# A change to a kernel

A Trainium2 kernel in raw Bass. Each change is traced through the code before it is run; then its result is given, and at the end why.

## The inputs

From the reference program:

~~~python
kernel_name = 'mk_adj_preln_d4_adj_r2_824bf8'
~~~

The reference program's inputs, by name, type and shape:

~~~text
x: float32 [4096, 128]
adj: int32 [4096, 4096]
L1_gnn_Wq: float32 [128, 128]
L1_gnn_Wk: float32 [128, 128]
L1_gnn_Wv: float32 [128, 128]
L1_gnn_W1: float32 [128, 128]
L1_gnn_b1: float32 [128]
L1_gnn_W2: float32 [128, 128]
L1_gnn_b2: float32 [128]
L2_gnn_W: float32 [4, 128]
L2_gnn_b: float32 [4]
L3_gnn_W: float32 [128, 128]
L3_gnn_a: float32 [256, 1]
~~~

## The kernel

This version passes the check below. Parts that the changes do not touch are left out, as marked.

~~~python
from contextlib import ExitStack, contextmanager
import concourse.bass as bass
from concourse import mybir
F32 = mybir.dt.float32
BF16 = mybir.dt.bfloat16
I32 = mybir.dt.int32
U32 = mybir.dt.uint32
ALU = mybir.AluOpType
ACT = mybir.ActivationFunctionType
AX = mybir.AxisListType
P = 128
LN_EPS = 1e-5
# ... lines 13 to 15 left out
HEADS = 4
LAYERS = 4
SLOTS = 24
# ... lines 19 to 25 stand in the diff
    eng.wait_ge(sem, value)
    eng.sem_inc(passed, 1)
class Chain:
    def __init__(self, eng, sem):
        self.eng, self.sem, self.n, self.steps = eng, sem, 0, 0
    def __call__(self, ins, passed=None):
        ins.then_inc(self.sem, 1)
        self.n = self.n + 1
        self.steps += 1
        if passed is None:
# ... lines 36 to 41 stand in the diff
        with self.eng.Fori(first, first + count) as i:
            self.n = start + (i - first) * steps
            yield i
        self.n = start + count * steps
        assert self.steps - seen == steps, (self.steps - seen, steps)
# ... lines 47 to 73 stand in the diff
    CH = N // 512
    Q = N // 1024
    x_rows = x.rearrange("(t p) d -> p t d", p=P)
    out_rows = out.rearrange("(t p) d -> p t d", p=P)
    with ExitStack() as ctx:
        def sb(name, shape, dt=F32):
            return ctx.enter_context(nc.sbuf_tensor(name, shape, dt))
        def pb(name, shape):
            return ctx.enter_context(nc.psum_tensor(name, shape, F32))
        def sem(name):
            return ctx.enter_context(nc.semaphore(name))
# ... lines 85 to 92 left out
        w_v1 = sb("w_v1", [P, D])
        w_a = sb("w_a", [P, 2])
        w_a2 = sb("w_a2", [P, P])
# ... lines 96 to 103 stand in the diff
        mean, gap, var = sb("mean", [P, T]), sb("gap", [P, T]), sb("var", [P, T])
        std, rstd, shift = sb("std", [P, T]), sb("rstd", [P, T]), sb("shift", [P, T])
        h_tile = sb("h_tile", [P, D])
# ... lines 107 to 114 left out
        adj_bufs = sb("adj_bufs", [P, 3, N], I32)
        work = sb("work", [P, 3, N])
        adj_tile = adj_bufs[:, 0, :]
        scores = work[:, 0, :]
        probs = work[:, 1, :]
        mask_b = work[:, 2, 0:N // 2].bitcast(BF16)
        chunk_a = sb("chunk_a", [P, 1024])
# ... lines 122 to 139 stand in the diff
        C = SLOTS + 1
        CT = C * T
        degree = sb("degree", [P, T])
        class_iota = work[:, 0, 0:CT]
        onehot = work[:, 0, CT:2 * CT]
        run_sum = [work[:, 0, 2 * CT:3 * CT], work[:, 0, 3 * CT:4 * CT]]
        class_total = work[:, 0, 4 * CT:5 * CT]
        filled = work[:, 1, 0:T * SLOTS]
# ... lines 148 to 151 left out
        place_u = sb("place_u", [P, T], U32)
        W3R = D + 1
        gathered = [work[:, 0, :], work[:, 1, :]]
        weighted = work[:, 2, :]
# ... lines 156 to 162 stand in the diff
        w0_rows = sb("w0_rows", [P, D])
        table_pad = sb("table_pad", [1, W3R])
        eps_col = sb("eps_col", [P, 1])
        slots_s = sb("slots_s", [P, 2, SLOTS], U32)
        node_s = sb("node_s", [P, 2, 1], U32)
        score_s = sb("score_s", [P, 2, SLOTS])
        prob_s = sb("prob_s", [P, 2, SLOTS])
# ... lines 170 to 175 left out
        sum_s = sb("sum_s", [P, 2, D])
# ... lines 177 to 179 left out
        rstd_s = sb("rstd_s", [P, 2, 1])
        shift_s = sb("shift_s", [P, 2, 1])
        h_s = sb("h_s", [P, 2, W3R])
# ... lines 183 to 189 stand in the diff
        ps_big = pb("ps_big", [P, 4, 512])
        ps_t = pb("ps_t", [P, 512])
# ... lines 192 to 197 stand in the diff
        ident_zeroed = sem("ident_zeroed")
        ident_ready = sem("ident_ready")
        wT_ready = sem("wT_ready")
# ... lines 201 to 203 left out
        dve_step = sem("dve_step")
        out_done = sem("out_done")
        def sems(name, *layers):
            return {layer: sem(f"{name}{layer}") for layer in layers or range(LAYERS)}
# ... lines 208 to 242 left out
        pads_in = sem("pads_in")
        scan_in = [sem("scan_in_even"), sem("scan_in_odd")]
        keys_made = sem("keys_made")
        squares_done = sem("squares_done")
# ... lines 247 to 250 left out
        rows_scattered = sem("rows_scattered")
        rows_sorted = sem("rows_sorted")
# ... lines 253 to 255 left out
        table0_in = sem("table0_in")
        slots_in = [sem(f"slots_in{b}") for b in range(2)]
        gather_in = [sem(f"gather_in{b}") for b in range(2)]
        gather_used = sem("gather_used")
# ... lines 260 to 273 left out
        table0_ready = sem("table0_ready")
        pad_row_ready = sem("pad_row_ready")
        node_zeroed = sem("node_zeroed")
        node_ready = sem("node_ready")
        iota_ready = sem("iota_ready")
        classes_ready = sem("classes_ready")
# ... lines 280 to 285 stand in the diff
        heads = [0, 1, HEADS, 1]
        @block.sync
        def _(sp):
            sp.dma_start(xs, x_rows).then_inc(x_in, 16)
            for dst, src in ((wq, Wq), (wk, Wk), (wv, Wv), (w1, W1), (w2, W2), (w3, W3)):
                sp.dma_start(dst[:, :], src).then_inc(weights_in, 16)
            for c in range(2):
                sp.dma_start(a_cols[:, c:c + 1], a3[c * D:(c + 1) * D, :]).then_inc(weights_in, 16)
            sp.dma_start(b1_col[:, :], b1.rearrange("(p o) -> p o", o=1)).then_inc(weights_in, 16)
            sp.dma_start(b2_rows[:, :], b2.partition_broadcast(P)).then_inc(weights_in, 16)
            sp.dma_start(head_cols[:, :], W2h.rearrange("k d -> d k"), allow_slow_non_contiguous=True).then_inc(weights_in, 16)
            sp.dma_start(head_bias[:, :], b2h.partition_broadcast(P)).then_inc(weights_in, 16)
# ... lines 298 to 329 stand in the diff
                sp.dma_start(xs, x_rows).then_inc(x_again, 16)
                for layer in range(LAYERS):
                    if layer:
                        sp.wait_ge(adj_free, layer * T)
                    sp.dma_start(adj_tile, adj[0:P, :]).then_inc(adj_in, 16)
                    with sp.Fori(1, T) as t:
                        sp.wait_ge(adj_free, layer * T + t)
                        sp.dma_start(adj_tile, adj[bass.ds(t * P, P), :]).then_inc(adj_in, 16)
                sp.wait_ge(x_updated, LAYERS * T)
                sp.dma_start(out_rows, xs).then_inc(out_done, 16)
                sp.wait_ge(out_done, 16)
            sp.wait_ge(flag_ready, 1)
# ... lines 342 to 347 left out
        def _(pool):
# ... lines 349 to 353 left out
            for m in (ident, ident_b):
                pool.affine_select(out=m[:, :], in_=m[:, :], compare_op=ALU.not_equal, fill=1.0, base=0,
                                   pattern=[[-1, P]], channel_multiplier=1).then_inc(ident_ready, 1)
            pool.memset(weight_squares[:, :], 0.0).then_inc(consts_ready, 1)
            pool.memset(minus_half[:, :], -0.5).then_inc(consts_ready, 1)
            pool.memset(eps_col[:, :], LN_EPS).then_inc(consts_ready, 1)
            pool.memset(bad_cols[:, :], 0.0).then_inc(consts_ready, 1)
            pool.affine_select(out=before_b[:, :], in_=ones_b[:, :], compare_op=ALU.is_gt, fill=0.0, base=0,
                               pattern=[[1, P]], channel_multiplier=-1).then_inc(consts_ready, 1)
            pool.iota(iota_n, [[1, N]], base=1, channel_multiplier=0,
                      allow_small_or_imprecise_dtypes=True).then_inc(iota_ready, 1)
# ... lines 365 to 371 stand in the diff
            pool.wait_ge(node_ready, 1)
            pool.wait_ge(places_ready, 1)
            for t in range(T):
                pool.indirect_dma_start(sorted_rows, bass.IndirectOffsetOnAxis(ap=place_u[:, t:t + 1], axis=0),
                                        rows[:, t, :], None).then_inc(rows_scattered, 16)
# ... lines 377 to 386 stand in the diff
                    def scatter(t, b):
                        wait_alone(pool, ready, t + 1, pool_passed)
                        last = layer == LAYERS - 1
# ... lines 390 to 406 stand in the diff
            bad = pool.value_load(bad_flag[0:1, 0:1])
            with pool.If(bad > 0):
# ... lines 409 to 412 left out
        def _(pe):
# ... lines 414 to 505 left out
            def sparse():
                for layer in range(LAYERS):
# ... lines 508 to 549 left out
                                      stop=True).then_inc(row_q_ready[layer], 1)
                    def body(t, b, half, slots, done):
                        finish_first(t, b)
# ... lines 553 to 559 stand in the diff
            with pe.If(bad > 0):
                dense()
# ... lines 562 to 564 left out
        def _(act):
            def row_tile(a, t):
                return a[:, bass.ds(t, 1), :].rearrange("p o d -> p (o d)")
# ... lines 568 to 570 left out
            def normalise(layer):
# ... lines 572 to 574 left out
                with act.Fori(0, T) as t:
                    act.wait_ge(h_stored[layer], t + 1)
                    if layer:
                        act.activation(h_tile[:, :], row_tile(xs, t), ACT.Relu, bias=shift[:, bass.ds(t, 1)],
                                       scale=rstd[:, bass.ds(t, 1)]).then_inc(h_ready[layer], 1)
                    else:
                        act.activation(h_tile[:, :], row_tile(hs, t), ACT.Copy).then_inc(h_ready[layer], 1)
            def finish(layer, n):
                if layer == 1:
                    act.wait_ge(hid_ready[layer], n + 1)
                    act.activation(hid_tile[:, :], ps_f[:, 0:P], ACT.Relu, bias=b1_col[:, :]).then_inc(hid_copied[layer], 1)
# ... lines 586 to 599 left out
            for i, (w, columns) in enumerate(((wq, D), (wk, D), (w3, D), (a_cols, 2), (head_cols, HEADS), (head_bias, HEADS))):
                act.activation(hT[:, i * D:i * D + columns], w[:, 0:columns], ACT.Square,
# ... lines 602 to 604 left out
            with act.Fori(0, T) as t:
                act.activation(row_tile(hs, t), row_tile(xs, t), ACT.Relu, bias=shift[:, bass.ds(t, 1)],
                               scale=rstd[:, bass.ds(t, 1)]).then_inc(table0_ready, 1)
# ... lines 608 to 614 stand in the diff
                normalise(0)
                for layer in range(1, LAYERS):
                    normalise(layer)
                    with act.Fori(0, T) as t:
                        attend(layer, t, scores, probs)
                        finish(layer, t)
            def sparse():
                for layer in range(LAYERS):
# ... lines 623 to 646 left out
                    def row_deviation(t, b):
# ... lines 648 to 650 left out
                        act.activation(std_s[:, b, :], mv_s[:, b, 1:2], ACT.Sqrt,
                                       bias=eps_col[:, :]).then_inc(row_std_ready[layer], 1)
                    def body(t, b, half, slots, done):
                        first = isinstance(t, int) and t == 0
                        if layer:
                            act.wait_ge(sparse_scores[layer], t + 1)
                            act.activation(prob_s[:, b, 0:slots], score_s[:, b, 0:slots], ACT.Exp, bias=negmax_s[:, b, :],
                                           accum_out=denom_s[:, b, :]).then_inc(sparse_probs[layer], 1)
                        if not first:
                            row_deviation(t - 1, 1 - b)
                        if layer in (1, 3):
                            act.wait_ge(uT_ready[layer], t + 1)
                            act.activation(uT_s[:, b, :], ps_uT[:, 0:P], ACT.Copy).then_inc(uT_copied[layer], 1)
                        if not first:
                            row_h(t - 1, 1 - b)
                        if layer == 1:
                            act.wait_ge(hid_ready[layer], t + 1)
                            act.activation(hid_s[:, b, :], ps_hid[:, 0:P], ACT.Relu,
                                           bias=b1_col[:, :]).then_inc(hid_copied[layer], 1)
# ... lines 670 to 676 stand in the diff
            bad = act.value_load(bad_flag[0:1, 0:1])
            with act.If(bad > 0):
                dense()
# ... lines 680 to 682 left out
        def _(dve):
            step = Chain(dve, dve_step)
            def row_tile(a, t):
                return a[:, bass.ds(t, 1), :].rearrange("p o d -> p (o d)")
# ... lines 687 to 693 left out
            dve.tensor_scalar(w_a2[:, :], ones[:, :], w_a[:, 1:2], None, ALU.mult).then_inc(products_copied, 1)
# ... lines 695 to 703 left out
            def layer_stats(layer):
# ... lines 705 to 711 left out
                dve.tensor_scalar(var[:, :], var[:, :], 1.0 / D, LN_EPS, ALU.mult, ALU.add).then_inc(var_ready[layer], 1)
                dve.wait_ge(std_ready[layer], 1)
                step(dve.reciprocal(rstd[:, :], std[:, :]))
                dve.scalar_tensor_tensor(out=shift[:, :], in0=mean[:, :], scalar=-0.5, in1=rstd[:, :],
                                         op0=ALU.mult, op1=ALU.mult).then_inc(norm_ready[layer], 1)
            def row_stats():
                with dve.Fori(0, T) as t:
                    dve.bn_stats(row_tile(stats, t), row_tile(xs, t)).then_inc(dve_step, 1)
                step.n = step.n + T
                dve.wait_ge(dve_step, step.n)
            def normalise(layer):
# ... lines 723 to 725 left out
                dve.sem_inc(h_stored[layer], 1)
                with dve.Fori(0, T) as t:
# ... lines 728 to 730 left out
                    dve.tensor_copy(hT[:, bass.ds(t * P, P)], ps_t[:, 0:P]).then_inc(h_stored[layer], 1)
                    dve.wait_ge(h_stored[layer], t + 2)
            def finish(layer, n, x_tile):
                if layer == 2:
                    dve.scalar_tensor_tensor(out=x_tile, in0=u_tile[:, :], scalar=rdenom[:, :], in1=x_tile,
                                             op0=ALU.mult, op1=ALU.add).then_inc(x_updated, 1)
                    dve.wait_ge(x_updated, layer * T + n + 1)
                    return
                dve.tensor_scalar(u_tile[:, :], u_tile[:, :], rdenom[:, :], None, ALU.mult).then_inc(u_ready[layer], 1)
# ... lines 740 to 742 left out
                if layer == 1:
                    step(dve.tensor_tensor(sum_tile[:, :], ps_e[:, 0:D], b2_rows[:, :], ALU.add))
                    dve.scalar_tensor_tensor(out=x_tile, in0=sum_tile[:, :], scalar=0.0, in1=x_tile,
                                             op0=ALU.max, op1=ALU.add).then_inc(x_updated, 1)
                else:
                    dve.tensor_scalar(sum_tile[:, :], ps_f[:, 0:D], 0.0, None, ALU.min).then_inc(elu_in[layer], 1)
                    dve.wait_ge(elu_exp[layer], n + 1)
                    step(dve.tensor_scalar(hid_tile[:, :], hid_tile[:, :], -1.0, None, ALU.add))
                    step(dve.scalar_tensor_tensor(out=sum_tile[:, :], in0=ps_f[:, 0:D], scalar=0.0,
# ... lines 752 to 789 stand in the diff
                                       degree[:, :].unsqueeze(1).to_broadcast([P, C, T]), ALU.is_equal))
                dve.tensor_copy(onehot_b[:, :], onehot).then_inc(onehot_ready, 1)
# ... lines 792 to 795 left out
                while reach < CT:
                    dst = run_sum[n % 2]
                    dve.tensor_copy(dst[:, 0:reach], src[:, 0:reach])
                    step(dve.tensor_tensor(dst[:, reach:], src[:, reach:], src[:, 0:CT - reach], ALU.add))
                    src, n, reach = dst, n + 1, 2 * reach
                step(dve.tensor_tensor(src, src, class_total, ALU.subtract))
                step(dve.tensor_tensor(src.rearrange("p (a b) -> p a b", a=2), src.rearrange("p (a b) -> p a b", a=2),
                                       ps_big[:, 0:2, 0:h2], ALU.add))
                step(dve.tensor_tensor(src, src, onehot, ALU.mult))
# ... lines 805 to 817 stand in the diff
                for i, ((first, slots), end) in enumerate(zip(RUNS, ends)):
                    step(dve.tensor_reduce(bad_cols[:, 7 + i:8 + i], full[:, first:end, slots], AX.X, ALU.max))
                step(dve.tensor_reduce(bad_cols[:, 7 + len(RUNS):8 + len(RUNS)], no_nbr[:, 0:T - 1], AX.X, ALU.max))
                step(dve.tensor_scalar(bad_cols[:, :], bad_cols[:, :], 0.0, None, ALU.is_gt))
                dve.tensor_reduce(bad_col[:, :], bad_cols[:, :], AX.X, ALU.add).then_inc(bad_ready, 1)
                dve.wait_ge(bad_summed, 1)
                dve.tensor_copy(bad_flag[:, :], ps_f[:, 0:1]).then_inc(flag_ready, 1)
            def dense_scores(layer, t):
                hT_tile = hT[:, bass.ds(t * P, P)]
                banks = CH * heads[layer]
                if layer == 1:
# ... lines 829 to 832 left out
                    for c in range(CH):
                        part = scores[:, c * 512:(c + 1) * 512]
                        dve.wait_ge(banks_ready[layer], t * banks + c + 1)
                        dve.tensor_tensor(part, part, ps_big[:, c % 2, :], ALU.add).then_inc(banks_used[layer], 1)
                    dve.wait_ge(banks_used[layer], (t + 1) * banks + 2)
                if layer == 2:
                    for k in range(HEADS):
                        ins = dve.tensor_scalar(queries[:, k, :], hT_tile, head_cols[:, k:k + 1], None, ALU.mult)
                    ins.then_inc(lhs_ready[layer], 1)
# ... lines 842 to 846 left out
                    for i in range(banks):
                        c, k = divmod(i, HEADS)
                        part = scores[:, c * 512:(c + 1) * 512]
                        dve.wait_ge(banks_ready[layer], t * banks + i + 1)
                        dve.tensor_scalar(chunk_b[:, :], ps_big[:, i % 2, :], head_bias[:, k:k + 1], None,
                                          ALU.add).then_inc(banks_used[layer], 1)
# ... lines 853 to 859 left out
                if layer == 3:
# ... lines 861 to 866 left out
                    for c in range(CH):
                        part = scores[:, c * 512:(c + 1) * 512]
                        dve.wait_ge(banks_ready[layer], t * banks + c + 1)
                        dve.tensor_scalar(chunk_b[:, :], ps_big[:, c % 2, :], f1_col[:, :], None,
                                          ALU.add).then_inc(banks_used[layer], 1)
# ... lines 872 to 877 left out
            def dense():
                dve.wait_ge(x_again, 16)
                normalise(0)
                dve.sem_inc(quarters_used, 2)
                with step.loop(T, P * Q) as t:
                    dve.wait_ge(adj_in, 16 * (t + 1))
                    dve.tensor_scalar(mask_b, adj_tile, 0.0, None, ALU.not_equal).then_inc(mask_ready, 1)
                    dve.wait_ge(mask_ready, t + 1)
                    dve.sem_inc(adj_free, 1)
                    with step.loop(P, Q) as r:
                        for q in range(Q):
                            dve.wait_ge(quarters_ready, (t * P + r) * Q + q + 1)
                            dve.tensor_tensor(chunk_a[:, :],
                                              ps_big[:, 2 * (q % 2):2 * (q % 2) + 2, :].rearrange("p a b -> p (a b)"),
                                              hT[:, q * 1024:(q + 1) * 1024], ALU.mult).then_inc(quarters_used, 1)
                            dve.wait_ge(quarters_used, (t * P + r) * Q + q + 3)
                            step(dve.tensor_reduce(quarter_max[:, q:q + 1], chunk_a[:, :], AX.X, ALU.max))
                        dve.tensor_reduce(maxT[:, bass.ds(r, 1)], quarter_max[:, :], AX.X, ALU.max).then_inc(row_max_taken, 1)
                        dve.wait_ge(row_max_taken, t * P + r + 1)
                    dve.sem_inc(maxT_ready, 1)
                    dve.wait_ge(max_ready, t + 1)
                    dve.tensor_tensor(row_tile(xs, t), row_tile(xs, t), ps_t[:, 0:P], ALU.add).then_inc(x_updated, 1)
# ... lines 900 to 902 left out
                for layer in range(1, LAYERS):
                    normalise(layer)
                    dve.sem_inc(banks_used[layer], 2)
                    with step.loop(T, STEPS[layer] + FINISH[layer] + 1) as t:
                        dense_scores(layer, t)
                        step(dve.tensor_reduce(max_col[:, :], scores, AX.X, ALU.max))
                        dve.tensor_scalar(negmax[:, :], max_col[:, :], -1.0, None, ALU.mult).then_inc(rowmax_ready[layer], 1)
                        dve.sem_inc(adj_free, 1)
                        dve.wait_ge(probs_ready[layer], t + 1)
                        step(dve.reciprocal(rdenom[:, :], denom[:, :]))
                        dve.wait_ge(pv_done[layer], (t + 1) * CH)
                        dve.tensor_copy(u_tile[:, :], ps_acc[:, 0:D]).then_inc(u_copied[layer], 1)
# ... lines 915 to 921 stand in the diff
                    if layer == 1:
                        dve.wait_ge(lhs_product[layer], 1)
                        dve.tensor_copy(queries[:, 0, :], ps_t[:, 0:P]).then_inc(lhs_ready[layer], 1)
                        dve.sem_inc(banks_used[layer], 2)
                        for c in range(CH):
                            dve.wait_ge(banks_ready[layer], c + 1)
                            dve.tensor_scalar(zero_scores[:, c * 512:(c + 1) * 512], ps_big[:, c % 2, :], -NEG_BIG, None,
                                              ALU.add).then_inc(banks_used[layer], 1)
# ... lines 930 to 935 left out
                        dve.tensor_scalar(zero_row[:, :], ps_acc[:, 0:D], rdenom[:, :], None, ALU.mult)\
                            .then_inc(zero_ready, 1)
                        dve.wait_ge(zero_ready, 1)
                    if layer >= 2:
                        dve.wait_ge(rowT_ready[layer - 1], T)
                        step(dve.tensor_scalar(zero_row[:, :], ps_acc[:, 0:D], 1.0 / N, None, ALU.mult))
                    def gathered_rows(b, slots):
# ... lines 943 to 953 stand in the diff
                        if layer < 3:
                            w = weighted[:, 0:slots * D].rearrange("p (k d) -> p k d", d=D)
                            step(dve.tensor_tensor(w, g, q_rows[:, bass.ds(t, 1), :].to_broadcast([P, slots, D]), ALU.mult))
                            step(dve.tensor_reduce(sc, w, AX.X, ALU.add))
                            if layer == 2:
                                step(dve.tensor_scalar(tmp, sc, head_bias[:, 0:1], None, ALU.add))
                        else:
                            step(dve.tensor_scalar(tmp, g[:, :, D], f1_rows[:, bass.ds(t, 1)], None, ALU.add))
# ... lines 962 to 964 left out
                        dve.tensor_reduce(negmax_s[:, b, :], sc, AX.X, ALU.max, negate=True).then_inc(sparse_scores[layer], 1)
                    def weigh(t, b, slots):
# ... lines 967 to 972 left out
                        dve.tensor_tensor(w, g, prob_s[:, b, 0:slots].unsqueeze(2).to_broadcast([P, slots, D]), ALU.mult)\
                            .then_inc(gather_used, 1)
                        dve.wait_ge(gather_used, t + 1 + layer * T)
                        step(dve.tensor_reduce(sum_s[:, b, :], w.rearrange("p k d -> p d k"), AX.X, ALU.add))
                        step(dve.tensor_scalar(sum_s[:, b, :], sum_s[:, b, :], rdenom_s[:, b, :], None, ALU.mult))
                        dve.scalar_tensor_tensor(out=u_s[:, b, :], in0=zero_row[:, :], scalar=no_nbr[:, bass.ds(t, 1)],
                                                 in1=sum_s[:, b, :], op0=ALU.mult, op1=ALU.add).then_inc(u_ready[layer], 1)
                    def update(t, b, before_it):
                        x_tile = row_tile(xs, t)
                        delta = ps_delta[:, 0:D]
                        if layer == 1:
                            dve.wait_ge(delta_ready[layer], t + 1)
                            step(dve.tensor_tensor(sum_s[:, b, :], delta, b2_rows[:, :], ALU.add))
                            step(dve.scalar_tensor_tensor(out=x_tile, in0=sum_s[:, b, :], scalar=0.0, in1=x_tile,
                                                          op0=ALU.max, op1=ALU.add), dve_passed)
                        if layer == 2:
                            dve.wait_ge(u_ready[layer], t + 1)
                            step(dve.tensor_tensor(x_tile, x_tile, u_s[:, b, :], ALU.add), dve_passed)
                        if layer == 3:
                            dve.wait_ge(elu_exp[layer], t + 1)
                            step(dve.tensor_scalar(hid_s[:, b, :], hid_s[:, b, :], 1.0, -1.0, ALU.min, ALU.add))
                            step(dve.scalar_tensor_tensor(out=sum_s[:, b, :], in0=delta, scalar=0.0, in1=hid_s[:, b, :],
# ... lines 995 to 1001 stand in the diff
                        dve.bn_aggr(mv_s[:, b, :], bn_s[:, b, :]).then_inc(bn_ready[layer], 1)
                    def norm(t, b, before_it):
                        if following == LAYERS:
# ... lines 1005 to 1009 left out
                        dve.tensor_copy(node_s[:, b, :], node_of(t))
# ... lines 1011 to 1013 left out
                    def node_of(t):
                        return rows[:, bass.ds(t, 1), W_NODE:W_NODE + 1].rearrange("p o k -> p (o k)")
                    def prepare(t, b):
                        if following == 1:
# ... lines 1018 to 1020 left out
                            dve.tensor_copy(hT[:, bass.ds(t * P, P)], ps_hT[:, 0:P]).then_inc(row_used[layer], 1)
# ... lines 1022 to 1025 left out
                    def body(t, b, half, slots, done):
                        first = isinstance(t, int) and t == 0
                        score(t, b, slots, done)
                        before_it = half if b == 0 else half
                        if b == 0:
                            before_it = half - 1
                        if not first:
                            update(t - 1, 1 - b, before_it)
                        weigh(t, b, slots)
# ... lines 1035 to 1042 stand in the diff
            row_stats()
            layer_stats(0)
            find_neighbours()
# ... lines 1046 to 1075 left out
~~~

## The check

Each version is built for the chip and then run in the instruction-level simulator with its race detector on. The run must end, and the outputs must be finite and agree with the reference within bounds. A version can fail by a data race, a semaphore race, a deadlock, NaN or inf, wrong values, a read of memory that it has not written, or a refusal by the build. The simulator fills memory that was never written with NaN and refuses most reads of bytes that still belong to an earlier tile.

## Change 1, to the kernel above

~~~diff
--- before.py
+++ after.py
@@ -19,7 +19,8 @@
 GROUP = 512
 TOP = 8
 PAD_BIAS = -1.0e30
-RUNS = [(0, 23), (1, 15), (2, 13), (4, 12), (8, 10), (16, 8), (20, 7), (24, 6)]
+RUNS = [(0, 23), (1, 15), (2, 13), (4, 12), (6, 11), (8, 10), (10, 9), (16, 8), (20, 7), (24, 6), (28, 5)]
+EARLY = 10
 W_NODE = SLOTS
 W_X = 32
 def wait_alone(eng, sem, value, passed):
@@ -36,6 +37,11 @@
             self.eng.wait_ge(self.sem, self.n)
         else:
             wait_alone(self.eng, self.sem, self.n, passed)
+    def mark(self, ins):
+        ins.then_inc(self.sem, 1)
+        self.n = self.n + 1
+        self.steps += 1
+        return self.n
     @contextmanager
     def loop(self, count, steps, first=0):
         start, seen = self.n, self.steps
@@ -47,27 +53,36 @@
         self.steps = seen + count * steps
 def later(t):
     return not (isinstance(t, int) and t < 2)
-def over_tiles(body, loop, tiles):
-    total = [0, 0]
+def slots_in_layer(slots, layer):
+    return max(slots - EARLY, 0) if layer == 0 else slots
+def over_tiles(body, loop, tiles, layer):
+    total = slots_before(layer, tiles)
     ends = [first for first, _ in RUNS[1:]] + [tiles]
-    for (first, slots), end in zip(RUNS, ends):
+    for (first, all_slots), end in zip(RUNS, ends):
+        slots = slots_in_layer(all_slots, layer)
         if end - first <= 2:
             for t in range(first, end):
                 total[t % 2] += slots
                 body(t, t % 2, t // 2, slots, total[t % 2])
             continue
-        with loop((end - first) // 2, first // 2) as half:
+        with loop((end - first) // 2, first // 2, slots) as half:
             for b in range(2):
-                body(2 * half + b, b, half, slots, (half - (first // 2 - 1)) * slots + total[b])
+                done = (half - (first // 2 - 1)) * slots + total[b] if slots else total[b]
+                body(2 * half + b, b, half, slots, done)
         for b in range(2):
             total[b] += (end - first) // 2 * slots
-def slots_of(tiles):
+def slots_before(layer, tiles):
     total = [0, 0]
     ends = [first for first, _ in RUNS[1:]] + [tiles]
-    for (first, slots), end in zip(RUNS, ends):
-        for t in range(first, end):
-            total[t % 2] += slots
+    for earlier in range(layer):
+        for (first, slots), end in zip(RUNS, ends):
+            for t in range(first, end):
+                total[t % 2] += slots_in_layer(slots, earlier)
     return total
+def loads_before(layer, tiles):
+    ends = [first for first, _ in RUNS[1:]] + [tiles]
+    return sum(t % 2 == 0 for earlier in range(layer) for (first, slots), end in zip(RUNS, ends)
+               for t in range(first, end) if slots_in_layer(slots, earlier))
 def build(nc, x, adj, Wq, Wk, Wv, W1, b1, W2, b2, W2h, b2h, W3, a3, out):
     N, D = x.shape
     T = N // P
@@ -96,8 +111,9 @@
         ones = sb("ones", [P, P])
         ident = sb("ident", [P, P])
         ident_b = sb("ident_b", [P, P], BF16)
-        rows = sb("rows", [P, T, W_X + D], U32)
-        xs = rows[:, :, W_X:].bitcast(F32)
+        rows = sb("rows", [P, T, W_X + 2 * D], U32)
+        xs = rows[:, :, W_X:W_X + D].bitcast(F32)
+        early_max = rows[:, :, W_X + D:].bitcast(F32)
         hs = sb("hs", [P, T, D])
         hT = sb("hT", [P, N])
         stats = sb("stats", [P, T, 6])
@@ -122,18 +138,20 @@
         chunk_b = sb("chunk_b", [P, 512])
         pT = sb("pT", [P, 2, 512])
         queries = sb("queries", [P, HEADS, P])
+        key = work[:, 0, :]
+        early_rows = work[:, 1, 0:2 * EARLY * D].rearrange("p (b k d) -> p b k d", b=2, d=D)
+        early_slots = sb("early_slots", [P, 2, SLOTS], U32)
         G8 = N // GROUP * TOP
         iota_n = work[:, 2, :]
         cand = sb("cand", [P, 2, 2, G8])
         top24 = sb("top24", [P, 2, SLOTS])
-        keys = sb("keys", [P, T, SLOTS])
+        pad_bias = sb("pad_bias", [P, T, SLOTS])
         group_full = sb("group_full", [P, T])
         square_sums = sb("square_sums", [P, T])
         weight_squares = sb("weight_squares", [P, 8])
         totals = sb("totals", [P, 8])
-        square_out = sb("square_out", [P, N], BF16)
         minus_half = sb("minus_half", [P, 1])
-        bad_cols = sb("bad_cols", [P, 16])
+        bad_cols = sb("bad_cols", [P, 8 + len(RUNS)])
         bad_col = sb("bad_col", [P, 1])
         bad_flag = sb("bad_flag", [P, 1], I32)
         small = sb("small", [P, 4])
@@ -156,7 +174,6 @@
         q_rows = adj_bufs[:, 2, :].bitcast(F32).rearrange("p (t d) -> p t d", d=D)
         zero_scores = adj_bufs[:, 0, :].bitcast(F32)
         zero_probs = adj_bufs[:, 1, :].bitcast(F32)
-        pad_bias = keys
         no_nbr = sb("no_nbr", [P, T])
         f1_rows = sb("f1_rows", [P, T])
         zero_row = sb("zero_row", [P, D])
@@ -183,7 +200,7 @@
         hT_s = sb("hT_s", [P, 2, P])
         widths = [D, D, D, W3R]
         tables = [nc.dram_tensor(f"table{layer}", (N + 1, widths[layer]), F32).ap() for layer in range(LAYERS)]
-        sorted_rows = nc.dram_tensor("sorted_rows", (N, W_X + D), U32).ap()
+        sorted_rows = nc.dram_tensor("sorted_rows", (N, W_X + 2 * D), U32).ap()
         f1_col = sb("f1_col", [P, 1])
         quarter_max = sb("quarter_max", [P, Q])
         maxT = sb("maxT", [P, P])
@@ -192,6 +209,7 @@
         ps_acc = pb("ps_acc", [P, 512])
         ps_e = pb("ps_e", [P, 512])
         ps_f = pb("ps_f", [P, 512])
+        square_out = hT[:, N // 2:].bitcast(BF16)
         ps_uT, ps_hid, ps_delta, ps_hT = (ps_big[:, i, :] for i in range(4))
         x_in = sem("x_in")
         weights_in = sem("weights_in")
@@ -280,6 +298,9 @@
         scan_done = sem("scan_done")
         dve_passed = sem("dve_passed")
         pool_passed = sem("pool_passed")
+        early_found = sem("early_found")
+        early_in = [sem(f"early_in{b}") for b in range(2)]
+        early_used = sem("early_used")
         final_ready = sems("final_ready", 3)
         block = ctx.enter_context(nc.Block())
         WEIGHTS = 16 * 13
@@ -298,32 +319,33 @@
             sp.dma_start(w0_rows[:, :], W2h[0, :].partition_broadcast(P)).then_inc(weights_in, 16)
             for b in range(2):
                 sp.dma_start(adj_bufs[:, b, :], adj[b * P:(b + 1) * P, :]).then_inc(scan_in[b], 16)
+            sp.wait_ge(table0_ready, T)
+            sp.dma_start(tables[0][1:N + 1, :].rearrange("(t p) d -> p t d", p=P), hs[:, :, :]).then_inc(table0_in, 16)
+            sp.wait_ge(pad_row_ready, 1)
+            for layer in range(LAYERS):
+                sp.dma_start(tables[layer][0:1, :], table_pad[:, 0:widths[layer]]).then_inc(pads_in, 16)
             with sp.Fori(1, T // 2) as half:
                 for b in range(2):
                     sp.wait_ge(keys_made, 2 * half + b - 1)
                     sp.wait_ge(squares_done, 2 * half + b - 1)
                     sp.dma_start(adj_bufs[:, b, :], adj[bass.ds((2 * half + b) * P, P), :]).then_inc(scan_in[b], 16)
-            sp.wait_ge(table0_ready, T)
-            sp.dma_start(tables[0][0:N, :].rearrange("(t p) d -> p t d", p=P), hs[:, :, :]).then_inc(table0_in, 16)
-            sp.wait_ge(pad_row_ready, 1)
-            for layer in range(LAYERS):
-                sp.dma_start(tables[layer][N:N + 1, :], table_pad[:, 0:widths[layer]]).then_inc(pads_in, 16)
             sp.wait_ge(rows_scattered, 16 * T)
             sp.dma_start(rows[:, :, :], sorted_rows.rearrange("(t p) w -> p t w", p=P)).then_inc(rows_sorted, 16)
             sp.wait_ge(table0_in, 16)
             sp.wait_ge(pads_in, 16 * LAYERS)
             def sparse():
-                all_slots = slots_of(T)
                 for layer in range(LAYERS):
                     def body(t, b, half, slots, done):
+                        if not slots:
+                            return
                         if not later(t):
                             if layer:
-                                sp.wait_ge(gather_in[b], 16 * layer * all_slots[b])
+                                sp.wait_ge(gather_in[b], 16 * slots_before(layer, T)[b])
                         else:
-                            sp.wait_ge(gather_in[b], 16 * (done - slots + layer * all_slots[b]))
+                            sp.wait_ge(gather_in[b], 16 * (done - slots))
                         sp.dma_start(slots_s[:, b, :], rows[:, bass.ds(t, 1), 0:SLOTS].rearrange("p o k -> p (o k)"))\
                             .then_inc(slots_in[b], 16)
-                    over_tiles(body, lambda count, first: sp.Fori(first, first + count), T)
+                    over_tiles(body, lambda count, first, slots: sp.Fori(first, first + count), T, layer)
                 for b in range(2):
                     sp.wait_ge(scattered[b], 16 * LAYERS * (T // 2))
             def dense():
@@ -365,7 +387,17 @@
             pool.memset(table_pad[:, :], 0.0).then_inc(pad_row_ready, 1)
             pool.memset(rows[:, :, SLOTS:W_X], 0).then_inc(node_zeroed, 1)
             pool.wait_ge(node_zeroed, 1)
-            pool.iota(rows[:, :, W_NODE:W_NODE + 1], [[P, T], [0, 1]], base=0, channel_multiplier=1).then_inc(node_ready, 1)
+            pool.iota(rows[:, :, W_NODE:W_NODE + 1], [[P, T], [0, 1]], base=1, channel_multiplier=1).then_inc(node_ready, 1)
+            pool.wait_ge(table0_in, 16)
+            pool.wait_ge(pads_in, 16 * LAYERS)
+            with pool.Fori(0, T // 2) as half:
+                for b in range(2):
+                    pool.wait_ge(early_used, 2 * half + b + 1)
+                    wait_alone(pool, early_found, 2 * half + b + 1, pool_passed)
+                    for k in range(EARLY):
+                        pool.indirect_dma_start(early_rows[:, b, k, :], None, tables[0],
+                                                bass.IndirectOffsetOnAxis(ap=early_slots[:, b, k:k + 1], axis=0))\
+                            .then_inc(early_in[b], 16)
             pool.wait_ge(scan_done, 1)
             pool.iota(class_iota.rearrange("p (c t) -> p c t", t=T), [[-1, C], [0, T]], base=SLOTS,
                       channel_multiplier=0, allow_small_or_imprecise_dtypes=True).then_inc(classes_ready, 1)
@@ -377,10 +409,7 @@
             def sparse():
                 for layer in range(LAYERS):
                     width = widths[layer]
-                    pool.wait_ge(pads_in, 16 * LAYERS)
-                    if layer == 0:
-                        pool.wait_ge(table0_in, 16)
-                    else:
+                    if layer:
                         for b in range(2):
                             pool.wait_ge(scattered[b], 16 * layer * (T // 2))
                     ready = {0: row_ready, 1: row_ready, 2: q_copied, 3: final_ready}[layer][layer]
@@ -390,17 +419,19 @@
                         dst, columns = (out, D) if last else (tables[layer + 1], widths[layer + 1])
                         pool.indirect_dma_start(dst, bass.IndirectOffsetOnAxis(ap=node_s[:, b, :], axis=0),
                                                 h_s[:, b, 0:columns], None).then_inc(scattered[b], 16)
+                    first_slot = EARLY if layer == 0 else 0
                     def body(t, b, half, slots, done):
                         if later(t):
                             pool.wait_ge(gather_used, t - 1 + layer * T)
-                        wait_alone(pool, slots_in[b], 16 * (half + 1 + layer * (T // 2)), pool_passed)
-                        for k in range(slots):
-                            pool.indirect_dma_start(gathered[b][:, k * width:(k + 1) * width], None, tables[layer],
+                        if slots:
+                            wait_alone(pool, slots_in[b], 16 * (half + 1 + loads_before(layer, T)), pool_passed)
+                        for k in range(first_slot, first_slot + slots):
+                            pool.indirect_dma_start(gathered[b][:, (k - first_slot) * width:(k - first_slot + 1) * width], None, tables[layer],
                                                     bass.IndirectOffsetOnAxis(ap=slots_s[:, b, k:k + 1], axis=0))\
                                 .then_inc(gather_in[b], 16)
                         if later(t):
                             scatter(t - 2, b)
-                    over_tiles(body, lambda count, first: pool.Fori(first, first + count), T)
+                    over_tiles(body, lambda count, first, slots: pool.Fori(first, first + count), T, layer)
                     scatter(T - 2, 0)
                     scatter(T - 1, 1)
             pool.wait_ge(flag_ready, 1)
@@ -553,7 +584,7 @@
                         if not (isinstance(t, int) and t == 0):
                             prepare(t - 1, 1 - b)
                         finish_last(t, b)
-                    over_tiles(body, lambda count, first: pe.Fori(first, first + count), T)
+                    over_tiles(body, lambda count, first, slots: pe.Fori(first, first + count), T, layer)
                     prepare(T - 1, 1)
             pe.wait_ge(flag_ready, 1)
             bad = pe.value_load(bad_flag[0:1, 0:1])
@@ -608,7 +639,7 @@
             with act.Fori(0, T // 2) as half:
                 for b in range(2):
                     act.wait_ge(scan_in[b], 16 * (half + 1))
-                    act.activation(square_out[:, :], adj_bufs[:, b, :], ACT.Square, bias=minus_half[:, :],
+                    act.activation(square_out, adj_bufs[:, b, :], ACT.Square, bias=minus_half[:, :],
                                    accum_out=square_sums[:, bass.ds(2 * half + b, 1)]).then_inc(squares_done, 1)
                     act.wait_ge(squares_done, 2 * half + b + 1)
             def dense():
@@ -670,7 +701,7 @@
                         if layer == 3:
                             act.wait_ge(delta_ready[layer], t + 1)
                             act.activation(hid_s[:, b, :], ps_delta[:, 0:P], ACT.Exp).then_inc(elu_exp[layer], 1)
-                    over_tiles(body, lambda count, first: act.Fori(first, first + count), T)
+                    over_tiles(body, lambda count, first, slots: act.Fori(first, first + count), T, layer)
                     row_deviation(T - 1, 1)
                     row_h(T - 1, 1)
             act.wait_ge(flag_ready, 1)
@@ -752,38 +783,77 @@
                                                   in1=hid_tile[:, :], op0=ALU.max, op1=ALU.add))
                     dve.tensor_tensor(x_tile, x_tile, sum_tile[:, :], ALU.add).then_inc(x_updated, 1)
                 dve.wait_ge(x_updated, layer * T + n + 1)
+            def search(t, b, half, multiply=True, rank=True, early=True):
+                c = 1 - b
+                quarter = N // 4
+                tops = [top24[:, c, i * TOP:(i + 1) * TOP] for i in range(SLOTS // TOP)]
+                def long(i):
+                    if multiply:
+                        part = slice(i * quarter, (i + 1) * quarter)
+                        return dve.tensor_tensor(key[:, part], adj_bufs[:, b, part], iota_n[:, part], ALU.mult)
+                if multiply:
+                    dve.wait_ge(dve_step, step.n)
+                    dve.wait_ge(scan_in[b], 16 * (half + 1))
+                    long(0)
+                if rank:
+                    dve.wait_ge(dve_step, step.n)
+                    dve.tensor_reduce(group_full[:, bass.ds(t - 1, 1)], cand[:, c, 0, TOP - 1:G8:TOP], AX.X, ALU.max)
+                    n = step.mark(dve.max(tops[0], cand[:, c, 0, :]))
+                long(1)
+                if rank:
+                    wait_alone(dve, dve_step, n, dve_passed)
+                    n = step.mark(dve.match_replace(cand[:, c, 1, :], tops[0], cand[:, c, 0, :], 0.0))
+                long(2)
+                if rank:
+                    wait_alone(dve, dve_step, n, dve_passed)
+                    n = step.mark(dve.max(tops[1], cand[:, c, 1, :]))
+                if multiply:
+                    long(3).then_inc(keys_made, 1)
+                if rank:
+                    wait_alone(dve, dve_step, n, dve_passed)
+                    n = step.mark(dve.match_replace(cand[:, c, 0, :], tops[1], cand[:, c, 1, :], 0.0))
+                def top(g):
+                    return dve.max(cand[:, b, 0, g * TOP:(g + 1) * TOP], key[:, g * GROUP:(g + 1) * GROUP])
+                groups = N // GROUP
+                if multiply:
+                    wait_alone(dve, keys_made, t + 1, dve_passed)
+                    for g in range(groups // 2):
+                        top(g)
+                if rank:
+                    wait_alone(dve, dve_step, n, dve_passed)
+                    n = step.mark(dve.max(tops[2], cand[:, c, 0, :]))
+                if early:
+                    dve.wait_ge(early_in[c], 16 * EARLY * (half + (b - 1)))
+                    dve.tensor_reduce(row_tile(early_max, t - 3), early_rows[:, c, :, :].rearrange("p k d -> p d k"),
+                                      AX.X, ALU.max).then_inc(early_used, 1)
+                if rank:
+                    dve.wait_ge(dve_step, n)
+                    dve.tensor_scalar(early_slots[:, c, :], top24[:, c, :], 0.0, float(N), ALU.max, ALU.min)\
+                        .then_inc(early_found, 1)
+                    dve.tensor_scalar(rows[:, bass.ds(t - 1, 1), 0:SLOTS].rearrange("p o k -> p (o k)"), top24[:, c, :],
+                                      0.0, float(N), ALU.max, ALU.min)
+                if multiply:
+                    for g in range(groups // 2, groups):
+                        last = top(g)
+                    step.mark(last)
             def find_neighbours():
                 dve.wait_ge(iota_ready, 1)
-                with step.loop(T // 2, 16) as half:
+                dve.sem_inc(early_used, 2)
+                for t in range(4):
+                    search(t, t % 2, t // 2, rank=t >= 1, early=t >= 3)
+                with step.loop(T // 2 - 2, 12, 2) as half:
                     for b in range(2):
-                        t = 2 * half + b
-                        key = work[:, b, :]
-                        dve.wait_ge(scan_in[b], 16 * (half + 1))
-                        dve.tensor_tensor(key, adj_bufs[:, b, :], iota_n, ALU.mult).then_inc(keys_made, 1)
-                        wait_alone(dve, keys_made, t + 1, dve_passed)
-                        for g in range(N // GROUP):
-                            top = dve.max(cand[:, b, 0, g * TOP:(g + 1) * TOP], key[:, g * GROUP:(g + 1) * GROUP])
-                        step(top)
-                        step(dve.tensor_reduce(group_full[:, bass.ds(t, 1)], cand[:, b, 0, TOP - 1:G8:TOP], AX.X, ALU.max),
-                             dve_passed)
-                        for i in range(SLOTS // TOP):
-                            tops = top24[:, b, i * TOP:(i + 1) * TOP]
-                            step(dve.max(tops, cand[:, b, i % 2, :]), dve_passed)
-                            if i < SLOTS // TOP - 1:
-                                step(dve.match_replace(cand[:, b, 1 - i % 2, :], tops, cand[:, b, i % 2, :], 0.0),
-                                     dve_passed)
-                        step(dve.tensor_copy(row_tile(keys, t), top24[:, b, :]))
+                        search(2 * half + b, b, half)
+                for t in range(T, T + 3):
+                    search(t, t % 2, t // 2, multiply=False, rank=t == T)
+                dve.wait_ge(early_used, T + 2)
+                dve.wait_ge(early_found, T)
             def sort_rows():
                 dve.sem_inc(scan_done, 1)
-                flat_keys = keys[:, :, :].rearrange("p t k -> p (t k)")
-                step(dve.tensor_scalar(filled, flat_keys, 0.0, None, ALU.is_gt))
-                step(dve.tensor_reduce(degree[:, :], filled.rearrange("p (t k) -> p t k", k=SLOTS), AX.X, ALU.add))
-                step(dve.scalar_tensor_tensor(out=filled, in0=filled, scalar=-(N + 1.0), in1=flat_keys,
-                                              op0=ALU.mult, op1=ALU.add))
-                step(dve.tensor_scalar(filled, filled, float(N), 0.0, ALU.add, ALU.max))
-                dve.wait_ge(node_ready, 1)
-                step(dve.tensor_scalar(rows[:, :, 0:SLOTS], filled.rearrange("p (t k) -> p t k", k=SLOTS), float(N),
-                                       None, ALU.min))
+                by_slot = filled.rearrange("p (t k) -> p t k", k=SLOTS)
+                step(dve.tensor_scalar(by_slot, rows[:, :, 0:SLOTS], 0.0, None, ALU.is_gt))
+                step(dve.tensor_reduce(degree[:, :], by_slot, AX.X, ALU.add))
+                dve.wait_ge(squares_done, T)
                 dve.wait_ge(classes_ready, 1)
                 step(dve.tensor_tensor(onehot.rearrange("p (c t) -> p c t", t=T),
                                        class_iota.rearrange("p (c t) -> p c t", t=T),
@@ -805,13 +875,12 @@
                 step(dve.tensor_reduce(place[:, :], src.rearrange("p (c t) -> p t c", t=T), AX.X, ALU.add))
                 dve.tensor_copy(place_u[:, :], place[:, :]).then_inc(places_ready, 1)
                 step(dve.tensor_reduce(bad_cols[:, 4:5], group_full[:, :], AX.X, ALU.max))
-                step(dve.tensor_reduce(bad_cols[:, 5:6], keys[:, :, SLOTS - 1], AX.X, ALU.max))
-                dve.wait_ge(squares_done, T)
+                step(dve.tensor_reduce(bad_cols[:, 5:6], onehot[:, 0:T], AX.X, ALU.max))
                 step(dve.tensor_scalar(square_sums[:, :], square_sums[:, :], N / 4.0, None, ALU.not_equal))
                 step(dve.tensor_reduce(bad_cols[:, 6:7], square_sums[:, :], AX.X, ALU.max))
                 dve.wait_ge(rows_sorted, 16)
-                full = filled.rearrange("p (t k) -> p t k", k=SLOTS)
-                step(dve.tensor_scalar(full, rows[:, :, 0:SLOTS], float(N), None, ALU.not_equal))
+                full = by_slot
+                step(dve.tensor_scalar(full, rows[:, :, 0:SLOTS], 0.0, None, ALU.is_gt))
                 step(dve.tensor_scalar(pad_bias[:, :, :], full, -PAD_BIAS, PAD_BIAS, ALU.mult, ALU.add))
                 step(dve.tensor_scalar(no_nbr[:, :], full[:, :, 0], -1.0, 1.0, ALU.mult, ALU.add))
                 ends = [first for first, _ in RUNS[1:]] + [T]
@@ -915,7 +984,6 @@
                         dve.wait_ge(u_copied[layer], t + 1)
                         finish(layer, t, row_tile(xs, t))
             def sparse():
-                all_slots = slots_of(T)
                 for layer in range(LAYERS):
                     following = layer + 1
                     width = widths[layer]
@@ -943,11 +1011,18 @@
                         return gathered[b][:, 0:slots * width].rearrange("p (k w) -> p k w", w=width)
                     def score(t, b, slots, done):
                         g = gathered_rows(b, slots)
-                        dve.wait_ge(gather_in[b], 16 * (done + layer * all_slots[b]))
+                        if slots:
+                            dve.wait_ge(gather_in[b], 16 * done)
+                        if layer == 0 and not slots:
+                            dve.tensor_tensor(row_tile(xs, t), row_tile(xs, t), row_tile(early_max, t), ALU.add)\
+                                .then_inc(gather_used, 1)
+                            wait_alone(dve, gather_used, t + 1 + layer * T, dve_passed)
+                            return
                         if layer == 0:
                             dve.tensor_reduce(sum_s[:, b, :], g.rearrange("p k d -> p d k"), AX.X, ALU.max)\
                                 .then_inc(gather_used, 1)
                             dve.wait_ge(gather_used, t + 1 + layer * T)
+                            step(dve.tensor_tensor(sum_s[:, b, :], sum_s[:, b, :], row_tile(early_max, t), ALU.max))
                             step(dve.tensor_tensor(row_tile(xs, t), row_tile(xs, t), sum_s[:, b, :], ALU.add), dve_passed)
                             return
                         sc, tmp = score_s[:, b, 0:slots], prob_s[:, b, 0:slots]
@@ -995,7 +1070,7 @@
                                                           op0=ALU.max, op1=ALU.add))
                             if later(t):
                                 dve.wait_ge(scattered[b], 16 * (before_it + layer * (T // 2)))
-                            dve.tensor_copy(node_s[:, b, :], node_of(t))
+                            dve.tensor_scalar(node_s[:, b, :], node_of(t), -1.0, None, ALU.add)
                             dve.tensor_tensor(h_s[:, b, 0:D], x_tile, sum_s[:, b, :], ALU.add).then_inc(final_ready[layer], 1)
                             return
                         step(dve.bn_stats(bn_s[:, b, :], x_tile), dve_passed)
@@ -1035,8 +1110,9 @@
                         if not first:
                             norm(t - 1, 1 - b, before_it)
                             prepare(t - 1, 1 - b)
-                    per_pair = [6, 20, 22, 16][layer]
-                    over_tiles(body, lambda count, first: step.loop(count, per_pair, first), T)
+                    def loop(count, first, slots):
+                        return step.loop(count, [8 if slots else 4, 20, 22, 16][layer], first)
+                    over_tiles(body, loop, T, layer)
                     update(T - 1, 1, T // 2 - 1)
                     norm(T - 1, 1, T // 2 - 1)
                     prepare(T - 1, 1)
~~~

### Trace

1. The hunks in order.
- Constants: `RUNS` has 11 entries, `EARLY = 10`.
- `Chain.mark` increments without a wait.
- `over_tiles` and `slots_before` count slots per layer, and `loads_before` counts loads.
- Buffers: `rows` grows by D words for `early_max`. `key` is `work[:,0]`, `early_rows` is in `work[:,1]`. `early_slots` and `pad_bias` are new, `keys` goes, `square_out` moves into the upper half of `hT`, and `bad_cols` widens.
- Semaphores `early_found`, `early_in[2]`, `early_used`.
- SP: table 0 and pad writes go before the scan loop; the pad row becomes row 0.
- Pool: node iota base 1, an early gather loop, layer 0 gathers from slot 10.
- PE and ACT: loop signatures, `square_out`.
- DVE: `search` replaces the scan, and sorting, `score`, the final node index and loop step counts change.

2. Shapes. `RUNS` reaches tile 28 and its last loop needs more tiles, so T = 32, N = 4096, D = 128 fit the code. `early_rows` takes 2·10·128 = 2560 of 4096 words. `square_out` is 2048 words, 4096 bf16. `bad_cols` has 19 columns, with 7+11 = 18 the last used. Growth is 16 KiB for `rows` less 8 KiB for `square_out`, plus 192 bytes; `keys` and `pad_bias` cancel. The total cannot be formed, since many allocations are left out.

3. Does `square_out` overwrite live `hT`? The weight squares write columns up to 5·128+4 = 644, below 2048. ACT waits `squares_done` between tiles. DVE now waits `dve.wait_ge(squares_done, T)` before the one-hot work, hence before any later `hT` write by `prepare` or `normalise`. Closed for the printed users.

4. Index convention. Keys are adj times `iota_n` (base 1), so a slot is node+1 and 0 means empty. `tables[0][1:N+1, :]` holds the nodes, row 0 the pad. Node iota base 1 makes the intermediate scatters hit node+1. The final write uses `node_of(t), -1.0 ... ALU.add`, giving 0..N-1 for `out`. Clamp N = 4096 stays inside N+1 rows. Agrees.

5. The start. Pool waits `table0_in` 16 and `pads_in` 64. SP issues these after `table0_ready` T and `pad_row_ready`. ACT's table loop stands before its scan loop, and the `table_pad` memset stands before Pool's wait. DVE runs `layer_stats(0)` before the scan. No cycle in these lines.

6. `search` by hand, data side.
- t=0: only `long(0..3)` and the maxima; one mark.
- t=1: waits `dve_step`, which covers the last maximum of tile 0, so `key` may be rewritten and cand[0] is complete. Then max, match_replace, max, match_replace, max, each waited on, with quarters of the new key between.
- `group_full` reads `cand[c,0]` before the second match_replace writes it; the reduce precedes a marked max in the same FIFO, and that mark is waited.
- The maxima begin after `keys_made` reaches t+1, set by the last quarter.

Could the next tile's maxima overwrite `cand[c,0]` too soon? `dve.wait_ge(dve_step, n)` follows the last max on it. Closed.

7. Step counts: five marks for ranking, one for the last maximum, six per tile, twelve per pair: `step.loop(T // 2 - 2, 12, 2)`. Covers t=4..31. The tail t=32 makes five, t=33 and 34 none.

8. Early semaphores. At t=3: c=0, half=1, `early_in[0]` ≥ 160, tile 0. At t=4: c=1, half=2, b-1=-1, ≥ 160, tile 1. At t=17: half=8, b=1, c=0, ≥ 1280, tile 14, eighth on its buffer. At t=34: half=17, b=0, c=1, ≥ 2560, tile 31, sixteenth. Ten DMAs share a semaphore; can a partial sum satisfy the wait? The Trainium skill's DMA page warns that later transfers can fill an earlier count. Here tile τ+2 starts only after `early_used` ≥ τ+3, that is 2 seeded plus reduces 0..τ, so each wait needs all ten complete. Closed.

9. `early_slots[c]` is rewritten for tile τ+2 in search(τ+3), after that search has waited for tile τ's gathers. Does a wait cycle arise? Tile t-3's gather needs `early_found` t-2, made in search(t-2), and `early_used` t-2, made before search(t). No.

10. The last `rows` slot write comes after `early_found` is incremented. Is it ordered before sorting reads it? Searches 33 and 34 issue later reduces on `early_used`, and `dve.wait_ge(early_used, T + 2)` waits for them; the PSUM page states VectorE's queue is strict FIFO. The last early reduce is covered too, so `filled` may reuse `work[:,1]` and Pool's class iota may reuse `work[:,0]` after `scan_done`.

11. The removed `dve.wait_ge(node_ready, 1)`: Pool writes columns 24..31, DVE columns 0..23. Pool itself waits `node_ready` and `places_ready` before the row scatter. Disjoint, and ordered where joined. `early_max` travels with the row in 288-word rows on both sides.

12. Overflow checks: `onehot[:, 0:T]` is class 24, equal to a filled slot 23. `onehot` is not in either `run_sum`, so it is intact. `full` becomes 0/1 by `is_gt` 0, so `pad_bias` and `no_nbr` keep their meaning. A run too short sends control to `dense`.

13. Layer 0 counts. Slots are 13,5,3,3,2,2,1,1 for tiles 0..7, then 0. Tiles 0..9 are unrolled; loops begin at half 5. `slots_in` gets four loads per parity, and `loads_before(1)` = 4. Layer 1 tile 0 waits 16·(0+1+4), the fifth load. `gather_in` at layer 1 tile 0 waits 16·(13+3+2+1) = 304 on b=0, exactly layer 0's even total. For layer 2, layer 1 adds 16 loads: 20. These match.

14. With no slots, DVE adds `early_max` to `xs`, increments `gather_used` and waits for t+1 before `bn_stats`. Pool's `gather_used` ≥ t-1 still counts one per tile. SP's body returns with no instructions, so its layer 0 loops are empty. DVE's loops with zero slots lose the one add step per tile of the passing count 6 and become 4; with slots 8. The assert in `Chain.loop` agrees.

15. `g = gathered_rows(b, slots)` makes an empty `0:0` view when slots is 0, which no instruction uses. Whether the builder objects to an empty view or an empty SP loop is not visible, so neither decides. Gathers 10..22 land at 0..12, and max with `early_max` completes the neighbourhood; pad zeros are harmless because `hs` comes from Relu.

16. Operand legality. The Pool gathers use SBUF and DRAM, not PSUM. The new DVE operations stay in SBUF, and the U32 outputs receive clamped whole numbers under 2^24. `wait_alone` precedes the max and match_replace instructions that need a wait.

17. No fault follows from the printed lines. The riskiest access is the reuse of `early_rows` and `early_slots`, closed by `pool.wait_ge(early_used, 2 * half + b + 1)` and the `early_in[c]` wait. Remaining risk lies in SBUF space, the empty view and left-out `hT` users. The forecast is a pass.

Verdict before the run: it passes the check (chance of passing: 72 in 100).

### Result

The version passed the check.

## Why change 1 passed

A near version failed with a data race:

~~~text
RaceCondition: Single-core race (core 0)
WRITE(rows) without proper synchronization with prior op READ(rows) which is DVE instruction #756, but this WRITE is only synchronized with DVE instructions through #754. The current op is SDMA packets on HWDGE queue of SP (qSPDynamicHW) engines 0,1,2,3,4,5,6,7,8,9,10,11,12,13,14,15 (#50 on engine 0).
Prior Instruction I-7817 : DVE TensorReduce wait:S[dve_step]>=259 out=[dt.float32@bad_cols_set+5:[[19, 128], [1, 1]]] in=[dt.uint32@rows_set+23:[[9216, 128], [288, 32]]] op=AluOpType.max axis=AxisListType.X  update:S[dve_step]++1
[cut]
~~~

From that version to this one:

~~~diff
--- before.py
+++ after.py
@@ -80,4 +80,8 @@
                 total[t % 2] += slots_in_layer(slots, earlier)
     return total
+def loads_before(layer, tiles):
+    ends = [first for first, _ in RUNS[1:]] + [tiles]
+    return sum(t % 2 == 0 for earlier in range(layer) for (first, slots), end in zip(RUNS, ends)
+               for t in range(first, end) if slots_in_layer(slots, earlier))
 def build(nc, x, adj, Wq, Wk, Wv, W1, b1, W2, b2, W2h, b2h, W3, a3, out):
     N, D = x.shape
@@ -333,4 +337,6 @@
                 for layer in range(LAYERS):
                     def body(t, b, half, slots, done):
+                        if not slots:
+                            return
                         if not later(t):
                             if layer:
@@ -418,5 +424,6 @@
                         if later(t):
                             pool.wait_ge(gather_used, t - 1 + layer * T)
-                        wait_alone(pool, slots_in[b], 16 * (half + 1 + layer * (T // 2)), pool_passed)
+                        if slots:
+                            wait_alone(pool, slots_in[b], 16 * (half + 1 + loads_before(layer, T)), pool_passed)
                         for k in range(first_slot, first_slot + slots):
                             pool.indirect_dma_start(gathered[b][:, (k - first_slot) * width:(k - first_slot + 1) * width], None, tables[layer],
@@ -869,5 +876,5 @@
                 dve.tensor_copy(place_u[:, :], place[:, :]).then_inc(places_ready, 1)
                 step(dve.tensor_reduce(bad_cols[:, 4:5], group_full[:, :], AX.X, ALU.max))
-                step(dve.tensor_reduce(bad_cols[:, 5:6], rows[:, :, SLOTS - 1], AX.X, ALU.max))
+                step(dve.tensor_reduce(bad_cols[:, 5:6], onehot[:, 0:T], AX.X, ALU.max))
                 step(dve.tensor_scalar(square_sums[:, :], square_sums[:, :], N / 4.0, None, ALU.not_equal))
                 step(dve.tensor_reduce(bad_cols[:, 6:7], square_sums[:, :], AX.X, ALU.max))
~~~

The easiest place to break is the reload of the sorted rows, `sp.dma_start(rows[:, :, :], sorted_rows...)`. Its printed wait is `sp.wait_ge(rows_scattered, 16 * T)`. Pool's scatters raise that count after `places_ready`, which DVE increments on `dve.tensor_copy(place_u[:, :], place[:, :])`. So the reload is ordered only behind DVE work up to that copy.

The near version read `rows[:, :, SLOTS - 1]` two DVE instructions later. Its message names the pair: SP's DMA writes `rows`, ordered only through DVE #754, while TensorReduce #756 reads `rows_set+23` into `bad_cols_set+5`. Counting back past the `group_full` reduce, #754 is likely the `place_u` copy.

This version reduces `onehot[:, 0:T]` there instead. The reload does not write those bytes, and the value serves the same test: class 0 has iota value 24, so a one means all 24 slots are filled. Later gathers into `gathered[0]`, which covers `onehot`, stand behind Pool's `pool.wait_ge(flag_ready, 1)`, which follows this reduce.

The remaining late read, `full` from `rows[:, :, 0:SLOTS]`, follows `dve.wait_ge(rows_sorted, 16)`. The kernel before the change read `keys`, a separate buffer. The deciding rule, that the write must be ordered after the earlier read, comes from the message.

On a chip. No chip run of this version is shown, and a pass in the simulator leaves that open.

The trace in hindsight. The forecast was right. The pass rested mainly on steps 6 to 10 and 13, whose counts hold. No step tested the SP reload of `rows` against DVE reads after `places_ready`; step 12 treated the `onehot` line only as a value, and step 17 named another access as riskiest.

False: step 2, "plus 192 bytes", omits `bad_cols` going from 16 to 19 columns, 12 more bytes, so 204. False: step 16, "`wait_alone` precedes the max and match_replace instructions that need a wait"; the first ranking max follows a plain `dve.wait_ge(dve_step, step.n)` and a reduce. Step 16's "the U32 outputs receive clamped whole numbers" is also false for `node_s`, which receives `node_of(t)` less 1 with no clamp.

The result settles step 2's space, step 15's empty view and empty SP loops, and step 17's left-out `hT` users for this check. Steps 3 and 5 spoke only for the printed lines.

To carry over. When a check moves from a private buffer to one that a DMA later reloads, find the last instruction of the reading engine that the DMA's wait chain covers, and see whether the new read is issued after it.
